# A change to a kernel

A Trainium2 kernel in raw Bass. Each change is traced through the code before it is run; then its result is given, and at the end why.

## The inputs

From the reference program:

~~~python
kernel_name = 'mk_adaln_d2_jaxref_r8_a44b1d'
~~~

The reference program's inputs, by name, type and shape:

~~~text
L0_attn_x: float32 [8, 1024, 128]
L0_attn_W_in: float32 [512, 128]
L0_attn_conv_w: float32 [256, 1, 4]
L0_attn_conv_b: float32 [256]
L0_attn_W_x: float32 [288, 256]
L0_attn_W_dt: float32 [256, 256]
L0_attn_b_dt: float32 [256]
L0_attn_A_log: float32 [256, 16]
L0_attn_D: float32 [256]
L0_attn_W_out: float32 [128, 256]
L0_attn_ln_g: float32 [128]
L0_attn_ln_b: float32 [128]
L0_ffn_w1_w: float32 [512, 128]
L0_ffn_w1_s: float32 [512]
L0_ffn_w2_w: float32 [512, 128]
L0_ffn_w2_s: float32 [512]
L0_ffn_h1_w: float32 [512, 512]
L0_ffn_h1_s: float32 [512]
L0_ffn_h2_w: float32 [512, 512]
L0_ffn_h2_s: float32 [512]
L0_ffn_w3_w: float32 [128, 512]
L0_ffn_w3_s: float32 [128]
L0_c: float32 [8, 128]
L0_wmod: float32 [128, 768]
L1_attn_W_in: float32 [128, 128]
L1_attn_ln_g: float32 [128]
L1_attn_ln_b: float32 [128]
L1_attn_W_gate: float32 [32, 128]
L1_attn_b_gate: float32 [32]
L1_attn_eig_raw: float32 [16]
L1_attn_W_out: float32 [128, 128]
L1_ffn_Wg: float32 [8, 128]
L1_ffn_bg: float32 [8]
L1_ffn_W1: float32 [8, 64, 128]
L1_ffn_W2: float32 [8, 128, 64]
L1_c: float32 [8, 128]
L1_wmod: float32 [128, 768]
~~~

## The kernel

This version passes the check below. Parts that the changes do not touch are left out, as marked.

~~~python
from contextlib import ExitStack
import concourse.bass as bass
from concourse import mybir
F32 = mybir.dt.float32
BF16 = mybir.dt.bfloat16
U32 = mybir.dt.uint32
ALU = mybir.AluOpType
ACT = mybir.ActivationFunctionType
P = 128
BATCH, L = 8, 1024
NT = L // P
HALF = 512
TH = HALF // P
DI = 256
ND = DI // P
NS = 16
TAPS = 4
HID = 512
NM = HID // P
# ... lines 20 to 37 left out
    V_COLS += _n
(SA0, CA0, G_LN, G_LB, SB0, CB0, G_FFN, SA1, CA1, G_ATT, SB1, CB1, G_MOE) = range(13)
# ... lines 40 to 85 stand in the diff
        used += cost
        plan[SLOTS[at]].append(stage)
# ... lines 88 to 108 stand in the diff
            h = at[0] if at else 0
# ... lines 110 to 135 stand in the diff
tanh_a tanh_b alpha a_shift cp cp_abs b_in bg_in c_in c_last q aq hout xpc xph q0
lg top idx gap tg wts one g_split gs exp_g gx""".split()
def build(nc, x, wts, vecs, pre, cmod, wmod, out):
    with ExitStack() as ctx:
        def sb(name, shape, dt=F32):
            return ctx.enter_context(nc.sbuf_tensor(name, shape, dt))
        def ps(name, shape):
            return ctx.enter_context(nc.psum_tensor(name, shape, F32))
        s = {n: ctx.enter_context(nc.semaphore("s_" + n)) for n in SEMS}
# ... lines 145 to 162 left out
        cur = sb("cur", [P, NVEC])
        cur_r = sb("cur_r", [P, NVEC])
        stat = sb("stat", [P, NT, 6])
        aggr = sb("aggr", [P, NT, 2])
# ... lines 167 to 174 stand in the diff
        b_hi = sb("b_hi", [P, 2, NT, NS], BF16)
        b_sb = sb("b_sb", [SPLIT * NS, L], BF16)
        b_spread = sb("b_spread", [P, 2, L])
        da = sb("da", [P, RING, L])
        hst = sb("hst", [P, RING, L])
        acc = sb("acc", [P, NT, DI])
        ycm = sb("ycm", [P, ND + 1, L])
        xpad = hst[:, :, :].rearrange("p a b -> p (a b)")[:, 0:2 * (L + 4)].rearrange("p (d t) -> p d t", d=2)
# ... lines 183 to 188 stand in the diff
        raggr = sb("raggr", [P, NT, 2])
        rrstd = sb("rrstd", [P, NT])
        rvar = sb("rvar", [P, NT])
        hc = sb("hc", [P, L])
        rows = sb("rows", [P, 2, P])
        w3g = sb("w3g", [P, NM, P])
        wog = sb("wog", [P, P])
        w2g = sb("w2g", [P, NM, P])
# ... lines 197 to 201 left out
        diag = hid[:, 3, 0:5 * P].rearrange("p (i c) -> p i c", c=P)
        rec = sb("rec", [P, L])
        xpc, al, ash, bb = hid[:, 0, :], hid[:, 1, :], hid[:, 2, :], hid[:, 3, :]
# ... lines 205 to 209 left out
        gap = sb("gap", [P, NT, 2])
# ... lines 211 to 217 left out
        def w(name, n, at=0):
            return W[:, W_AT[name] + at:W_AT[name] + at + n]
        def v(name, i=0, n=1):
            return V[:, V_AT[name] + i:V_AT[name] + i + n]
        def half(ap, h):
            return ap[:, h * HALF:(h + 1) * HALF]
# ... lines 224 to 234 left out
        with nc.Block() as block:
            @block.sync
            def _(sp):
# ... lines 238 to 246 left out
            def _(pool):
# ... lines 248 to 258 left out
            def _(act):
# ... lines 260 to 265 left out
            def _(pe):
# ... lines 267 to 277 left out
            def _(dve):
# ... lines 279 to 307 left out
                    link(nc.vector.tensor_scalar(vec[:, :, i], mod[:, m, :], 1.0, None, ALU.add))
                for i, g, col in ((G_LN, 0, v("ln_g")), (G_LB, 0, v("ln_b")), (G_FFN, 1, v("w3_s"))):
# ... lines 310 to 318 stand in the diff
                return bank[k]
            def take(pe, name):
                k, _, reader, count = banks[name]
                if reader:
                    pe.wait_ge(s[reader], count)
                return bank[k]
            def filled(ins, name):
                ins.then_inc(bank_full[banks[name][0]], 1)
# ... lines 327 to 345 stand in the diff
                    def turn(name, src, sem, count):
                        pe.wait_ge(sem, count)
                        o = take(pe, name)
# ... lines 349 to 369 stand in the diff
                                for h in range(2):
                                    o = take(pe, ("dt", m, h))
# ... lines 372 to 391 left out
                    def scan(t):
                        n, c = t // 2, t % 2
                        if n + 3 < NS:
                            i = 2 * (n + 3) + c
                            if i == 0:
                                pe.wait_ge(s["b_sb"], 2)
                            else:
                                pe.wait_ge(s["b_spread"], i)
                            nc.tensor.matmul(bspr[:], sel_b[:, n + 3, :], half(b_sb[:], c), start=True,
                                             stop=True).then_inc(s["b_full"], 1)
                        if 0 <= n < NS:
                            pe.wait_ge(s["h_done"], 2 * n + 2)
                            if n >= 1:
                                pe.wait_ge(s["acc"], TH * (2 * n - 1 + c))
                            for jj in range(TH):
                                for d in range(ND):
                                    at = (c * TH + jj) * P
# ... lines 409 to 414 stand in the diff
                            pe.wait_ge(s["diag"], 5)
                            for name, a, n in (("rows0", 0, 4), ("rows1", 4, 1)):
# ... lines 417 to 421 left out
                        elif kind == "mix":
                            h = stage[1]
                            o = take(pe, stage)
                            for jj in range(TH):
                                t = (h * TH + jj) * P
                                for k in range(ND + 1):
                                    rhs = w("w_out", P, k * P) if k < ND else ident[:]
                                    last = nc.tensor.matmul(o[:, jj * P:(jj + 1) * P], ycm[:, k, t:t + P], rhs,
                                                            start=(k == 0), stop=(k == ND))
# ... lines 431 to 440 stand in the diff
                                       (part, h, m))
                        elif kind in ("hidden1", "hidden2"):
                            h, m = stage[1:]
                            wt, src, sem = ("h1", h0, s["h0"]) if kind == "hidden1" else ("h2", g1, s["g1"])
                            o = take(pe, stage)
                            for k in range(NM):
                                if m == 0:
                                    pe.wait_ge(sem, NM * h + k + 1)
# ... lines 449 to 451 left out
                        elif kind == "down":
                            h = stage[1]
                            pe.wait_ge(s["g2"], NM * (h + 1))
                            pe.wait_ge(s["w3g"], 1)
                            o = take(pe, stage)
                            for jj in range(TH):
                                for k in range(NM):
                                    last = nc.tensor.matmul(o[:, jj * P:(jj + 1) * P], g2[:, k, jj * P:(jj + 1) * P],
                                                            w3g[:, k, :], start=(k == 0), stop=(k == NM - 1))
# ... lines 461 to 467 stand in the diff
                                last = nc.tensor.matmul(o[:, jj * P:(jj + 1) * P], hc[:, t:t + P], w("b_in", P),
                                                        start=True, stop=True)
                            filled(last, stage)
                        elif kind == "gates":
                            pe.wait_ge(s["xpc"], 2)
                            for h in range(2):
                                for i, part in enumerate(("alpha", "beta")):
                                    o = take(pe, (part, h))
                                    filled(nc.tensor.matmul(o[:], w("b_gate", P, i * P), half(xpc, h), start=True,
                                                            stop=True), (part, h))
                        elif kind == "att_out":
                            pe.wait_ge(s["hout"], 1)
                            pe.wait_ge(s["wog"], 1)
                            h = stage[1]
                            o = take(pe, stage)
                            for jj in range(TH):
                                t = (h * TH + jj) * P
                                last = nc.tensor.matmul(o[:, jj * P:(jj + 1) * P], rec[:, t:t + P], wog[:],
# ... lines 486 to 492 stand in the diff
                                                        w("e_gate", EXPERTS), start=True, stop=True)
                            filled(last, "logits")
# ... lines 495 to 502 left out
                        elif kind == "expert":
# ... lines 504 to 509 left out
                            filled(nc.tensor.matmul(o[:], sel_g[:, 2 * m:2 * m + 2, :].rearrange("p a b -> p (a b)"),
                                                    half(g_sb[:], h), start=True, stop=True), ("exp_g", h, m))
                        elif kind == "combine":
                            h = stage[1]
                            pe.wait_ge(s["gx"], NM * (h + 1))
                            pe.wait_ge(s["w2g"], 1)
                            o = take(pe, stage)
                            for jj in range(TH):
                                for k in range(NM):
# ... lines 519 to 525 stand in the diff
                                o = take(pe, ("y_t", d, h))
                                for jj in range(TH):
# ... lines 528 to 550 stand in the diff
                            for d in range(ND):
                                for h in range(2):
                                    o = full(act, ("xs", d, h))
# ... lines 554 to 564 stand in the diff
                                                 bias=v("conv_b", d)).then_inc(s["u"], 1)
                        if k == 5:
# ... lines 567 to 578 left out
                        elif k == 7:
                            for h in range(2):
                                o = full(act, ("b_t", h))
                                nc.scalar.activation(half(b_sb[:], h), o[0:SPLIT * NS, :], ACT.Copy).then_inc(
                                    s["b_sb"], 1)
                    def scan(t):
                        n, c = t // 2, t % 2
                        if n + 3 < NS:
                            m = n + 3
                            act.wait_ge(s["b_full"], 2 * m + c + 1)
                            if m >= 2:
                                act.wait_ge(s["dbu"], 2 * m - 2)
                            nc.scalar.activation(half(b_spread[:, m % 2, :], c), bspr[:], ACT.Copy).then_inc(
                                s["b_spread"], 1)
                        if t % EXPS == 0:
                            for i in range(t + 4, min(t + 4 + EXPS, 2 * NS)):
                                act.wait_ge(s["delta"], 2)
                                if i >= RING:
# ... lines 597 to 603 stand in the diff
                        if kind == "turn":
                            n, h = stage[1:]
                            o = full(act, stage)
                            if n == 3:
                                nc.scalar.activation(half(xpc, h), o[:], ACT.Identity, bias=v("l_b"),
                                                     scale=v("l_g")).then_inc(s["xpc"], 1)
                            else:
                                bias, scale = {1: (SB0, CB0), 2: (SA1, CA1), 4: (SB1, CB1)}[n]
                                nc.scalar.activation(half(hc[:], h), o[:], ACT.Identity, bias=cur_r[:, bias:bias + 1],
                                                     scale=cur_r[:, scale:scale + 1]).then_inc(s["hc"], 1)
                        elif kind == "gated":
                            h, m = stage[1:]
                            o = full(act, ("gated_a", h, m))
                            if NM * h + m:
                                act.wait_ge(s["h0"], NM * h + m)
                            nc.scalar.activation(ga[:], o[:], ACT.Silu, scale=v("w1_s", m)).then_inc(s["gate_a"], 1)
                        elif kind in ("hidden1", "hidden2"):
                            h, m = stage[1:]
                            dst, col, sem = (g1, "h1_s", s["g1"]) if kind == "hidden1" else (g2, "h2_s", s["g2"])
                            o = full(act, stage)
                            nc.scalar.activation(dst[:, m, :], o[:], ACT.Gelu, scale=v(col, m)).then_inc(sem, 1)
                        elif kind == "gates":
                            for h in range(2):
                                for i, (part, dst, sem) in enumerate((("alpha", al, s["tanh_a"]), ("beta", bb, s["tanh_b"]))):
# ... lines 628 to 633 left out
                        elif stage == ("route", 1):
                            act.wait_ge(s["gap"], 1)
                            nc.scalar.activation(gap[:, :, 0:1], gap[:, :, 0:1], ACT.Tanh, scale=0.5).then_inc(s["tg"], 1)
                        elif stage == ("route", 3):
                            for h in range(2):
                                o = full(act, ("g_t", h))
                                nc.scalar.activation(half(g_sb[:], h), o[0:SPLIT * EXPERTS, :], ACT.Copy).then_inc(s["gs"], 1)
                        elif kind == "expert":
# ... lines 642 to 656 stand in the diff
                        j = slice(h * TH, (h + 1) * TH)
                        pool.wait_ge(s_ag, 8 * n + 4 * (h + 1))
                        nc.gpsimd.tensor_scalar(vr[:, j], ag[:, j, 1], EPS, None, ALU.add).then_inc(s_vr, 1)
                        pool.wait_ge(s_vr, 2 * n + h + 1)
                        nc.gpsimd.tensor_tensor(rs[:, j], vr[:, j], mhalf[:, j], ALU.pow).then_inc(s_rs, 1)
                    def mixer_in(k):
                        if k == 0:
                            for h in range(2):
                                inv_std(0, h, aggr, var, rstd, s["p_aggr"], s["p_var"], s["p_rstd"])
                        elif k == 7:
                            for d in range(ND):
                                pool.wait_ge(s["delta"], d + 1)
                                nc.gpsimd.tensor_tensor(du[:, d, :], delta[:, d, :], u[:, d, :], ALU.mult).then_inc(
                                    s["du"], 1)
                            pool.wait_ge(s["du"], 2)
                    def scan(t):
                        n, c = t // 2, t % 2
                        if 0 <= n + 2 < NS:
                            i = 2 * (n + 2) + c
                            pool.wait_ge(s["b_spread"], 2 * (n + 2) + 2)
                            if i >= RING:
# ... lines 678 to 695 stand in the diff
                        for jj in range(TH):
                            nc.vector.bn_stats(st[:, h * TH + jj, :], src(jj)).then_inc(s_st, 1)
                        dve.wait_ge(s_st, 8 * n + 4 * (h + 1))
                        for jj in range(TH):
                            nc.vector.bn_aggr(ag[:, h * TH + jj, :], st[:, h * TH + jj, :]).then_inc(s_ag, 1)
                    def normalize(n, h, src, ag, rs, dst, s_ag, s_rs, s_nm):
                        dve.wait_ge(s_ag, 8 * n + 4 * (h + 1))
                        dve.wait_ge(s_rs, 2 * n + h + 1)
                        for jj in range(TH):
                            j = h * TH + jj
                            nc.vector.tensor_scalar(dst[:, j, :], src(jj), ag[:, j, 0:1], rs[:, j:j + 1], ALU.subtract,
                                                    ALU.mult).then_inc(s_nm, 1)
                    def norm_source(n, h):
                        if n in (0, 3):
                            o = full(dve, ("mix" if n == 0 else "proj", h))
                            return lambda jj: o[:, jj * P:(jj + 1) * P]
# ... lines 712 to 718 stand in the diff
                        nc.vector.tensor_copy(cur_r[:], vec[:, bass.ds(b - 1, 1), :].rearrange("p o n -> p (o n)")
                                              ).then_inc(s["cur_r"], 1)
                        dve.wait_ge(s["cur_r"], 1)
                        for i, col in enumerate((G_LN, G_LB, G_FFN, G_ATT, G_MOE)):
                            nc.vector.tensor_scalar(diag[:, i, :], ident[:], cur_r[:, col:col + 1], None,
                                                    ALU.mult).then_inc(s["diag"], 1)
                        o = full(dve, "rows0")
                        nc.vector.tensor_copy(rows[:].rearrange("p a c -> p (a c)"), o[:, 0:2 * P]).then_inc(
                            s["rows"], 1)
                        nc.vector.tensor_tensor(w3g[:], w("w3", NM * P).rearrange("p (k c) -> p k c", k=NM),
                                                o[:, None, 2 * P:3 * P].to_broadcast([P, NM, P]), ALU.mult
                                                ).then_inc(s["w3g"], 1)
                        nc.vector.tensor_tensor(wog[:], w("b_out", P), o[:, 3 * P:4 * P], ALU.mult).then_inc(
                            s["wog"], 1)
                        o = full(dve, "rows1")
                        nc.vector.tensor_tensor(w2g[:], w("e2", NM * P).rearrange("p (k c) -> p k c", k=NM),
# ... lines 735 to 745 stand in the diff
                        dve.wait_ge(s["x_g2"], 1)
                        nc.vector.tensor_tensor(xr[:], xr[:], rn[:], ALU.add).then_inc(s["x_upd"], 1)
# ... lines 748 to 754 left out
                    def mixer_in(k):
                        if k == 0:
                            nc.vector.tensor_copy(cur[:], vec[:, bass.ds(b, 1), :].rearrange("p o n -> p (o n)")
                                                  ).then_inc(s["cur"], 1)
# ... lines 759 to 765 left out
                        elif k in (3, 4):
# ... lines 767 to 769 left out
                            for i in range(TAPS):
# ... lines 771 to 773 left out
                                else:
                                    dve.wait_ge(s["conv"], TAPS * d + i)
                                    ins = nc.vector.scalar_tensor_tensor(out=u[:, d, :], in0=xpad[:, d, i:i + L],
# ... lines 777 to 789 left out
                    def scan(t):
# ... lines 791 to 797 left out
                        if t >= 1:
# ... lines 799 to 802 left out
                            else:
                                dve.wait_ge(s["acc"], TH * (2 * n - 1 + c))
                            for jj in range(TH):
# ... lines 806 to 809 left out
                                else:
                                    ins = nc.vector.scalar_tensor_tensor(out=acc[:, j, :], in0=ht[c][:, jj, :],
# ... lines 812 to 814 left out
                    def rest(stage):
                        kind = stage[0]
                        if kind == "rows":
                            rows_out()
                        elif kind == "mixed":
# ... lines 820 to 831 stand in the diff
                            dve.wait_ge(s["gate_a"], NM * h + m + 1)
# ... lines 833 to 839 stand in the diff
                                                    ALU.add).then_inc(s["alpha"], 1)
                            dve.wait_ge(s["alpha"], 1)
                            nc.vector.tensor_copy(ash[:, 1:L], al[:, 0:L - 1]).then_inc(s["a_shift"], 1)
                            dve.wait_ge(s["a_shift"], 1)
                            nc.vector.memset(ash[:, 0:L:CHUNK], 0.0).then_inc(s["a_shift"], 1)
# ... lines 845 to 906 left out
                        elif kind == "weigh":
                            h, m = stage[2:]
# ... lines 909 to 915 stand in the diff
                                o = full(dve, ("y_t", d, h))
                                i = 2 * d + h + 1
                                nc.vector.scalar_tensor_tensor(out=half(ycm[:, d, :], h), in0=half(u[:, d, :], h),
                                                               scalar=v("d", d), in1=o[:], op0=ALU.mult,
                                                               op1=ALU.add).then_inc(s["y_sum"], 1)
# ... lines 921 to 941 stand in the diff
    from concourse.bass_utils import run_bass_kernel_spmd
# ... lines 943 to 974 left out
~~~

## The check

Each version is built for the chip and then run in the instruction-level simulator with its race detector on. The run must end, and the outputs must be finite and agree with the reference within bounds. A version can fail by a data race, a semaphore race, a deadlock, NaN or inf, wrong values, a read of memory that it has not written, or a refusal by the build. The simulator fills memory that was never written with NaN and refuses most reads of bytes that still belong to an earlier tile.

## Change 1, to the kernel above

~~~diff
--- before.py
+++ after.py
@@ -40,46 +40,44 @@
 NVEC = 13
 RING = 6
 EXPS = 4
-STEPS_IN = 8
 TICKS = range(-6, 2 * NS + 1)
-SLOTS = [("in", k) for k in range(STEPS_IN)] + [("scan", t) for t in TICKS] + [("out", 0)]
-IN_ROOM = 4.5
-SCAN_ROOM = 2.45
-def rest_stages():
-    out = [(("rows",), 1, 0)]
-    out += [(("mix", h), 2.6, 0) for h in range(2)]
-    out += [((kind, 0, h), 0, 0) for h in range(2) for kind in ("stat", "rstd")]
-    out += [(("apply", 0, 0), 0, 1), (("apply", 0, 1), 0, 0), (("mixed",), 0, 0)]
-    out += [((kind, 1, h), 0, 0) for h in range(2) for kind in ("stat", "rstd")]
-    out += [((kind, 1, h), c, g) for h in range(2) for kind, c, g in (("apply", 0, 1 - h), ("turn", 0.4, 0))]
-    for h in range(2):
-        out += [(("gated", h, m), 1.7, m == 0) for m in range(NM)]
-        out += [(("hidden1", h, m), 3.4, m == 0) for m in range(NM)]
-        if h == 1:
-            out += [(("stat", 2, 0), 0, 0), (("rstd", 2, 0), 0, 0), (("apply", 2, 0), 0, 1), (("turn", 2, 0), 0.4, 0)]
-        out += [(("hidden2", h, m), 3.4, m == 0) for m in range(NM)]
-        out += [(("down", h), 3.4, 1)]
-    out += [(("stat", 2, 1), 0, 1), (("rstd", 2, 1), 0, 0), (("apply", 2, 1), 0, 1), (("turn", 2, 1), 0.4, 0)]
-    out += [(("proj", h), 0.8, 0) for h in range(2)]
-    out += [((kind, 3, h), 0, 1 if (kind, h) == ("stat", 0) else 0) for h in range(2) for kind in ("stat", "rstd")]
-    out += [((kind, 3, h), c, g) for h in range(2) for kind, c, g in (("apply", 0, 1 - h), ("turn", 0.4, 0))]
+Z_TICK = 27
+IN_STEPS = [0, None, 1, 2, None, 3, None, 4, None, 5, None, None, 6, None, 7, None]
+SLOTS = [("in", i) for i in range(len(IN_STEPS))] + [("scan", t) for t in TICKS] + [("out", 0)]
+IN_ROOM = 2.0
+SCAN_ROOM = 2.35
+def norm_stages(n):
+    out = [((kind, n, h), 0, (kind, h) == ("stat", 0)) for h in range(2) for kind in ("stat", "rstd")]
+    return out + [((kind, n, h), c, g) for h in range(2) for kind, c, g in (("apply", 0, 1 - h), ("turn", 0.4, 0))]
+def block1_stages():
+    out = norm_stages(2) + [(("proj", h), 0.8, 0) for h in range(2)] + norm_stages(3)
     out += [(("gates",), 3.4, 0)] + [(("recur", k), 0, 1) for k in range(5)]
-    out += [(("att_out", h), 0.8, 0) for h in range(2)]
-    out += [((kind, 4, h), 0, 1 if (kind, h) == ("stat", 0) else 0) for h in range(2) for kind in ("stat", "rstd")]
-    out += [((kind, 4, h), c, g) for h in range(2) for kind, c, g in (("apply", 0, 1 - h), ("turn", 0.4, 0))]
+    out += [(("att_out", h), 0.8, 1 - h) for h in range(2)] + norm_stages(4)
     out += [(("route", 0), 0.8, 0), (("route", 1), 0, 1), (("route", 2), 0, 1), (("route", 3), 0.8, 0)]
     for h in range(2):
         out += [(("expert", h, m), 1.1, m == 0) for m in range(NM)]
         out += [(("combine", h), 3.4, 1)]
     return out
+def block0_stages():
+    out = [(("rows",), 1, 1)]
+    out += [(("mix", h), 2.6, 0) for h in range(2)]
+    out += [((kind, 0, h), 0, 0) for h in range(2) for kind in ("stat", "rstd")]
+    out += [(("apply", 0, 0), 0, 1), (("apply", 0, 1), 0, 0), (("mixed",), 0, 0)] + norm_stages(1)
+    for h in range(2):
+        out += [(("gated", h, m), 1.7, m == 0) for m in range(NM)]
+        out += [(("hidden1", h, m), 3.4, m == 0) for m in range(NM)]
+        out += [(("hidden2", h, m), 3.4, m == 0) for m in range(NM)]
+        out += [(("down", h), 3.4, 1)]
+    return out
 LATER = {"gated": "gate", "down": "add", "att_out": "add", "expert": "weigh", "combine": "add"}
-def rest_plan(overlap):
+def rest_plan(do_ffn, do_block1):
     plan = {slot: [] for slot in SLOTS}
     late = {slot: [] for slot in SLOTS}
-    at, room, used = 0, IN_ROOM, 0
-    for stage, cost, gap in rest_stages():
+    at, used = 0, 0
+    rooms = [IN_ROOM if slot[0] == "in" else SCAN_ROOM for slot in SLOTS]
+    for stage, cost, gap in block1_stages() * do_block1 + block0_stages() * do_ffn:
         at += gap
-        while overlap and used > sum(IN_ROOM if k < STEPS_IN else SCAN_ROOM for k in range(at + 1)):
+        while used > sum(rooms[:at + 1]):
             at += 1
         if at >= len(SLOTS) - 1:
             raise ValueError(f"no slot left at {stage}")
@@ -88,21 +86,25 @@
         if stage[0] in LATER:
             late[SLOTS[at + 1]].append((LATER[stage[0]],) + stage)
     return {slot: late[slot] + plan[slot] for slot in SLOTS}
-def bank_plan(do_scan, do_rest, plan):
+def rest_counts(do_block1):
+    if do_block1:
+        return {2: 0, 3: 1, 4: 2, 0: 3, 1: 4}, {2: 0, 4: 2, 1: 4}, 4
+    return {0: 0, 1: 1}, {1: 0}, 0
+def bank_plan(do_scan, do_block1, plan):
     uses = []
+    norm_at, turned_at, x_at = rest_counts(do_block1)
     for slot in SLOTS:
         if do_scan:
             uses += {
                 ("in", 1): [(("in_t", h), "hcm", h + 1) for h in range(2)],
                 ("in", 2): [(("xs", d, h), "xs_sb", 2 * d + h + 1) for d in range(ND) for h in range(2)],
-                ("in", 3): [(("z", 0, h), "z", h + 1) for h in range(2)],
-                ("in", 4): [(("z", 1, h), "z", h + 3) for h in range(2)],
+                ("scan", Z_TICK): [(("z", d, h), "z", 2 * d + h + 1) for d in range(ND) for h in range(2)],
                 ("in", 5): [(("dt", d, h), "abs_dt", 2 * d + h + 1) for d in range(ND) for h in range(2)]
                 + [("bc", "c_sb", 1)],
                 ("in", 7): [(("b_t", 0), "b_sb", 1), (("b_t", 1), "b_sb", 2)],
                 ("out", 0): [(("y_t", d, h), "y_sum", 2 * d + h + 1) for d in range(ND) for h in range(2)],
-            }.get(slot, [])
-        for stage in plan[slot] if do_rest else ():
+            }.get((slot[0], IN_STEPS[slot[1]]) if slot[0] == "in" else slot, [])
+        for stage in plan[slot]:
             kind, *at = stage
             if kind in LATER.values():
                 continue
@@ -110,26 +112,26 @@
             i = NM * h + at[1] + 1 if len(at) == 2 else 0
             if kind == "turn":
                 n, h = at
-                uses += [(stage, "xpc", h + 1) if n == 3 else (stage, "hc", {1: 0, 2: 2, 4: 4}[n] + h + 1)]
+                uses += [(stage, "xpc", h + 1) if n == 3 else (stage, "hc", turned_at[n] + h + 1)]
             elif kind == "route":
                 uses += {0: [("logits", "lg", 1)], 3: [(("g_t", 0), "gs", 1), (("g_t", 1), "gs", 2)]}.get(h, [])
             else:
                 uses += {
                     "rows": [("rows0", "wog", 1), ("rows1", "w2g", 1)],
-                    "mix": [(stage, "r_norm", 4 * (h + 1))],
+                    "mix": [(stage, "r_norm", 8 * norm_at[0] + 4 * (h + 1))],
                     "gated": [(("gated_a", *at), "gate_a", i), (("gated_b", *at), "h0", i)],
                     "hidden1": [(stage, "g1", i)],
                     "hidden2": [(stage, "g2", i)],
-                    "down": [(stage, "x_upd", 2 + h)],
-                    "proj": [(stage, "r_norm", 24 + 4 * (h + 1))],
+                    "down": [(stage, "x_upd", x_at + 2 + h)],
+                    "proj": [(stage, "r_norm", 8 * norm_at.get(3, 0) + 4 * (h + 1))],
                     "gates": [((part, x), sem, x + 1) for x in range(2)
                               for part, sem in (("alpha", "tanh_a"), ("beta", "tanh_b"))],
-                    "att_out": [(stage, "x_upd", 4 + h)],
+                    "att_out": [(stage, "x_upd", 1 + h)],
                     "expert": [(("exp_h", *at), "exp_g", i), (("exp_g", *at), "gx", i)],
-                    "combine": [(stage, "x_upd", 6 + h)],
+                    "combine": [(stage, "x_upd", 3 + h)],
                 }.get(kind, [])
     return {name: (i % 3, i // 3, *(uses[i - 3][1:] if i >= 3 else (None, 0))) for i, (name, _, _) in enumerate(uses)}
-SEMS = """x_in cur cur_r rest_x_in diag rows w3g wog w2g stored
+SEMS = """res x_in cur cur_r rest_x_in diag rows w3g wog w2g stored
 p_stat p_aggr p_var p_rstd p_norm hcm pad xs_sb conv u z relu_dt abs_dt exp_dt ln_dt delta du bc_split b_sb c_sb
 b_full b_spread da dbu h_done ht_full acc y_sum y
 r_stat r_aggr r_var r_rstd r_norm on_g x_g2 x_upd hc gate_a h0 g1 g2
@@ -167,8 +169,9 @@
         rstd = sb("rstd", [P, NT])
         var = sb("var", [P, NT])
         u = sb("u", [P, ND, L])
-        zs = sb("zs", [P, ND, L])
+        hcm = sb("hcm", [P, L])
         delta = sb("delta", [P, ND, L])
+        zs = delta
         du = sb("du", [P, ND, L])
         c_tok = sb("c_tok", [P, NT, NS])
         b_tok = sb("b_tok", [P, NT, SPLIT * NS])
@@ -183,6 +186,7 @@
         soft = da[:, 0:2, :]
         xt = da[:, 2, :].rearrange("p (j c) -> p j c", c=P)
         xn = da[:, 3, :].rearrange("p (j c) -> p j c", c=P)
+        xq = sb("xq", [P, NT, P])
         xr = sb("xr", [P, NT, P])
         rn = sb("rn", [P, NT, P])
         rstat = sb("rstat", [P, NT, 6])
@@ -310,9 +314,10 @@
                     link(nc.vector.tensor_scalar(vec[:, :, i], mag[:, g, :], col, None, ALU.mult))
                 link(nc.vector.tensor_scalar(vec[:, :, G_ATT], mag[:, 2, :], 0.5, None, ALU.mult))
                 link(nc.vector.tensor_scalar(vec[:, :, G_MOE], mag[:, 3, :], 2.0, None, ALU.mult))
-        def body(do_scan, do_rest, load_next, b):
-            plan = rest_plan(do_scan)
-            banks = bank_plan(do_scan, do_rest, plan)
+        def body(do_scan, do_ffn, do_block1, load_next, b):
+            plan = rest_plan(do_ffn, do_block1)
+            banks = bank_plan(do_scan, do_block1, plan)
+            norm_at, turned_at, x_at = rest_counts(do_block1)
             def full(eng, name):
                 k, n, _, _ = banks[name]
                 eng.wait_ge(bank_full[k], n + 1)
@@ -327,19 +332,18 @@
             with nc.Block() as block:
                 @block.sync
                 def _(sp):
-                    if do_rest:
-                        sp.dma_start(xr[:], x[bass.ds(b - 1, 1)].rearrange("o (j p) c -> p (o j) c", p=P)).then_inc(
+                    if do_ffn:
+                        sp.dma_start(xq[:], x[bass.ds(b - 1, 1)].rearrange("o (j p) c -> p (o j) c", p=P)).then_inc(
                             s["rest_x_in"], 16)
+                    if do_block1:
+                        sp.wait_ge(s["x_upd"], 4)
+                        sp.dma_start(out[bass.ds(b - 2, 1)].rearrange("o (j p) c -> p (o j) c", p=P), xr[:]).then_inc(
+                            s["stored"], 16)
+                        sp.wait_ge(s["stored"], 16)
                     if load_next:
                         sp.wait_ge(s["h_done"], 2 * NS)
                         sp.dma_start(xt, x[bass.ds(b + 1, 1)].rearrange("o (j p) c -> p (o j) c", p=P)).then_inc(
                             s["x_in"], 16)
-                    if do_rest:
-                        sp.wait_ge(s["x_upd"], 7)
-                        sp.dma_start(out[bass.ds(b - 1, 1)].rearrange("o (j p) c -> p (o j) c", p=P), xr[:]).then_inc(
-                            s["stored"], 16)
-                        sp.wait_ge(s["stored"], 16)
-                    if load_next:
                         sp.wait_ge(s["x_in"], 16)
                 @block.tensor
                 def _(pe):
@@ -349,21 +353,19 @@
                         for jj in range(TH):
                             last = nc.tensor.transpose(o[:, jj * P:(jj + 1) * P], src(jj), ident[:])
                         filled(last, name)
+                    def project(part, at):
+                        for d in range(ND):
+                            for h in range(2):
+                                o = take(pe, (part, d, h))
+                                filled(nc.tensor.matmul(o[:], w("w_in", P, at + d * P), half(hcm[:], h), start=True,
+                                                        stop=True), (part, d, h))
                     def mixer_in(k):
                         if k == 1:
                             for h in range(2):
                                 turn(("in_t", h), lambda jj: xn[:, h * TH + jj, :], s["p_norm"], 4 * (h + 1))
-                        elif k in (2, 3, 4):
-                            if k == 2:
-                                pe.wait_ge(s["hcm"], 2)
-                            uses = [("xs", d, h) for d in range(ND) for h in range(2)] if k == 2 else \
-                                [("z", k - 3, h) for h in range(2)]
-                            for name in uses:
-                                part, d, h = name
-                                at = (DI if part == "z" else 0) + d * P
-                                o = take(pe, name)
-                                filled(nc.tensor.matmul(o[:], w("w_in", P, at), half(ycm[:, ND, :], h), start=True,
-                                                        stop=True), name)
+                        elif k == 2:
+                            pe.wait_ge(s["hcm"], 2)
+                            project("xs", 0)
                         elif k == 5:
                             pe.wait_ge(s["u"], 2)
                             for m in range(ND):
@@ -409,6 +411,8 @@
                                     last = nc.tensor.transpose(ht[c][:, jj, d * P:(d + 1) * P],
                                                                hst[:, (2 * n + d) % RING, at:at + P], ident[:])
                             last.then_inc(s["ht_full"], 1)
+                        if t == Z_TICK:
+                            project("z", DI)
                     def rest(stage):
                         kind = stage[0]
                         if kind == "rows":
@@ -431,10 +435,11 @@
                             filled(last, stage)
                         elif kind == "turn":
                             n, h = stage[1:]
-                            turn(stage, lambda jj: rn[:, h * TH + jj, :], s["r_norm"], 8 * n + 4 * (h + 1))
+                            turn(stage, lambda jj: rn[:, h * TH + jj, :], s["r_norm"],
+                                 8 * norm_at[n] + 4 * (h + 1))
                         elif kind == "gated":
                             h, m = stage[1:]
-                            pe.wait_ge(s["hc"], 1 + h)
+                            pe.wait_ge(s["hc"], turned_at[1] + 1 + h)
                             for part, wt in (("gated_a", "w1"), ("gated_b", "w2")):
                                 o = take(pe, (part, h, m))
                                 filled(nc.tensor.matmul(o[:], w(wt, P, m * P), half(hc[:], h), start=True, stop=True),
@@ -461,7 +466,7 @@
                             filled(last, stage)
                         elif kind == "proj":
                             h = stage[1]
-                            pe.wait_ge(s["hc"], 3 + h)
+                            pe.wait_ge(s["hc"], 1 + h)
                             o = take(pe, stage)
                             for jj in range(TH):
                                 t = (h * TH + jj) * P
@@ -486,7 +491,7 @@
                                                         start=True, stop=True)
                             filled(last, stage)
                         elif stage == ("route", 0):
-                            pe.wait_ge(s["hc"], 6)
+                            pe.wait_ge(s["hc"], 4)
                             o = take(pe, "logits")
                             for j in range(NT):
                                 last = nc.tensor.matmul(o[:, j * EXPERTS:(j + 1) * EXPERTS], hc[:, j * P:(j + 1) * P],
@@ -519,7 +524,7 @@
                                     last = nc.tensor.matmul(o[:, jj * P:(jj + 1) * P], h0[:, k, jj * P:(jj + 1) * P],
                                                             w2g[:, k, :], start=(k == 0), stop=(k == NM - 1))
                             filled(last, stage)
-                    def mixer_end(_):
+                    def mixer_end():
                         pe.wait_ge(s["acc"], NT * NS)
                         for d in range(ND):
                             for h in range(2):
@@ -528,23 +533,24 @@
                                     last = nc.tensor.transpose(o[:, jj * P:(jj + 1) * P],
                                                                acc[:, h * TH + jj, d * P:(d + 1) * P], ident[:])
                                 filled(last, ("y_t", d, h))
-                    for slot in SLOTS:
+                    for slot, k in SLOTS:
                         if do_scan:
-                            step = {"in": mixer_in, "scan": scan, "out": mixer_end}[slot[0]]
-                            step(slot[1])
-                        if do_rest:
-                            for stage in plan[slot]:
-                                rest(stage)
+                            if slot == "in":
+                                mixer_in(IN_STEPS[k])
+                            elif slot == "scan":
+                                scan(k)
+                            else:
+                                mixer_end()
+                        for stage in plan[slot, k]:
+                            rest(stage)
                 @block.scalar
                 def _(act):
                     def mixer_in(k):
                         if k == 1:
                             act.wait_ge(s["cur"], 1)
-                            if do_rest:
-                                full(act, ("mix", 1))
                             for h in range(2):
                                 o = full(act, ("in_t", h))
-                                nc.scalar.activation(half(ycm[:, ND, :], h), o[:], ACT.Identity,
+                                nc.scalar.activation(half(hcm[:], h), o[:], ACT.Identity,
                                                      bias=cur[:, SA0:SA0 + 1],
                                                      scale=cur[:, CA0:CA0 + 1]).then_inc(s["hcm"], 1)
                         elif k == 2:
@@ -554,11 +560,7 @@
                                     at = TAPS - 1 + h * HALF
                                     nc.scalar.activation(xpad[:, d, at:at + HALF], o[:], ACT.Copy).then_inc(
                                         s["xs_sb"], 1)
-                        elif k in (3, 4):
-                            for h in range(2):
-                                o = full(act, ("z", k - 3, h))
-                                nc.scalar.activation(half(zs[:, k - 3, :], h), o[:], ACT.Silu).then_inc(s["z"], 1)
-                        if k in (4, 5):
+                        elif k in (4, 5):
                             d = k - 4
                             act.wait_ge(s["conv"], TAPS * (d + 1))
                             nc.scalar.activation(u[:, d, :], u[:, d, :], ACT.Silu,
@@ -597,7 +599,13 @@
                                     act.wait_ge(s["h_done"], i - RING + 1)
                                 nc.scalar.activation(da[:, i % RING, :], delta[:, i % 2, :], ACT.Exp,
                                                      scale=neg_a[:, i % 2, i // 2:i // 2 + 1]).then_inc(s["da"], 1)
-                    def mixer_end(_):
+                        if t == Z_TICK:
+                            act.wait_ge(s["da"], 2 * NS)
+                            for d in range(ND):
+                                for h in range(2):
+                                    o = full(act, ("z", d, h))
+                                    nc.scalar.activation(half(zs[:, d, :], h), o[:], ACT.Silu).then_inc(s["z"], 1)
+                    def mixer_end():
                         pass
                     def rest(stage):
                         kind = stage[0]
@@ -642,15 +650,18 @@
                             h, m = stage[1:]
                             o = full(act, ("exp_h", h, m))
                             if h == 1 and m == 0:
-                                act.wait_ge(s["x_upd"], 6)
+                                act.wait_ge(s["x_upd"], 3)
                             nc.scalar.activation(h0[:, m, :], o[:], ACT.Gelu).then_inc(s["exp_g"], 1)
-                    for slot in SLOTS:
+                    for slot, k in SLOTS:
                         if do_scan:
-                            step = {"in": mixer_in, "scan": scan, "out": mixer_end}[slot[0]]
-                            step(slot[1])
-                        if do_rest:
-                            for stage in plan[slot]:
-                                rest(stage)
+                            if slot == "in":
+                                mixer_in(IN_STEPS[k])
+                            elif slot == "scan":
+                                scan(k)
+                            else:
+                                mixer_end()
+                        for stage in plan[slot, k]:
+                            rest(stage)
                 @block.gpsimd
                 def _(pool):
                     def inv_std(n, h, ag, vr, rs, s_ag, s_vr, s_rs):
@@ -678,18 +689,24 @@
                                 pool.wait_ge(s["ht_full"], 2 * ((i - RING) // 2) + 2)
                             nc.gpsimd.tensor_tensor(hst[:, i % RING, :], du[:, c, :], b_spread[:, (n + 2) % 2, :],
                                                     ALU.mult).then_inc(s["dbu"], 1)
-                    def mixer_end(_):
-                        pass
+                    def mixer_end():
+                        if do_ffn:
+                            full(pool, ("mix", 1))
+                        nc.gpsimd.tensor_copy(ycm[:, ND, :], hcm[:]).then_inc(s["res"], 1)
                     def rest(stage):
                         if stage[0] == "rstd":
-                            inv_std(*stage[1:], raggr, rvar, rrstd, s["r_aggr"], s["r_var"], s["r_rstd"])
-                    for slot in SLOTS:
+                            n, h = stage[1:]
+                            inv_std(norm_at[n], h, raggr, rvar, rrstd, s["r_aggr"], s["r_var"], s["r_rstd"])
+                    for slot, k in SLOTS:
                         if do_scan:
-                            step = {"in": mixer_in, "scan": scan, "out": mixer_end}[slot[0]]
-                            step(slot[1])
-                        if do_rest:
-                            for stage in plan[slot]:
-                                rest(stage)
+                            if slot == "in":
+                                mixer_in(IN_STEPS[k])
+                            elif slot == "scan":
+                                scan(k)
+                            else:
+                                mixer_end()
+                        for stage in plan[slot, k]:
+                            rest(stage)
                 @block.vector
                 def _(dve):
                     def statistics(n, h, src, st, ag, s_st, s_ag):
@@ -712,7 +729,8 @@
                         return lambda jj: xr[:, h * TH + jj, :]
                     def add_half(name, h, count):
                         o = full(dve, name)
-                        dve.wait_ge(s["x_upd"], count)
+                        if count:
+                            dve.wait_ge(s["x_upd"], count)
                         xh = xr[:, h * TH:(h + 1) * TH, :].rearrange("p j c -> p (j c)")
                         nc.vector.tensor_tensor(xh, o[:], xh, ALU.add).then_inc(s["x_upd"], 1)
                     def rows_out():
@@ -735,11 +753,13 @@
                                                 o[:, None, 0:P].to_broadcast([P, NM, P]), ALU.mult).then_inc(
                             s["w2g"], 1)
                     def mixed():
+                        if do_block1:
+                            dve.wait_ge(s["stored"], 16)
                         dve.wait_ge(s["rest_x_in"], 16)
                         dve.wait_ge(s["rows"], 1)
-                        nc.vector.tensor_tensor(xr[:], xr[:], rows[:, None, 1, :].to_broadcast([P, NT, P]),
+                        nc.vector.tensor_tensor(xr[:], xq[:], rows[:, None, 1, :].to_broadcast([P, NT, P]),
                                                 ALU.add).then_inc(s["x_g2"], 1)
-                        dve.wait_ge(s["r_norm"], 8)
+                        dve.wait_ge(s["r_norm"], 8 * norm_at[0] + 8)
                         nc.vector.tensor_tensor(rn[:], rn[:], rows[:, None, 0, :].to_broadcast([P, NT, P]),
                                                 ALU.mult).then_inc(s["on_g"], 1)
                         dve.wait_ge(s["on_g"], 1)
@@ -820,12 +840,12 @@
                             mixed()
                         elif kind == "stat":
                             n, h = stage[1:]
-                            if n in (1, 2, 4):
-                                dve.wait_ge(s["x_upd"], {1: 1, 2: 2 + h, 4: 4 + h}[n])
-                            statistics(n, h, norm_source(n, h), rstat, raggr, s["r_stat"], s["r_aggr"])
+                            if n in (1, 4):
+                                dve.wait_ge(s["x_upd"], x_at + 1 if n == 1 else 1 + h)
+                            statistics(norm_at[n], h, norm_source(n, h), rstat, raggr, s["r_stat"], s["r_aggr"])
                         elif kind == "apply":
                             n, h = stage[1:]
-                            normalize(n, h, norm_source(n, h), raggr, rrstd, rn, s["r_aggr"], s["r_rstd"], s["r_norm"])
+                            normalize(norm_at[n], h, norm_source(n, h), raggr, rrstd, rn, s["r_aggr"], s["r_rstd"], s["r_norm"])
                         elif kind == "gate":
                             h, m = stage[2:]
                             o = full(dve, ("gated_b", h, m))
@@ -833,7 +853,8 @@
                             nc.vector.scalar_tensor_tensor(out=h0[:, m, :], in0=o[:], scalar=v("w2_s", m), in1=ga[:],
                                                            op0=ALU.mult, op1=ALU.mult).then_inc(s["h0"], 1)
                         elif kind == "add":
-                            add_half(stage[1:], stage[2], stage[2] + {"down": 1, "att_out": 3, "combine": 5}[stage[1]])
+                            before = {"down": x_at + 1, "att_out": 0, "combine": 2}[stage[1]]
+                            add_half(stage[1:], stage[2], stage[2] + before)
                         elif stage == ("recur", 0):
                             dve.wait_ge(s["tanh_a"], 2)
                             nc.vector.tensor_scalar(al, al, eig_half[:], eig_half[:], ALU.mult,
@@ -909,7 +930,7 @@
                             o = full(dve, ("exp_g", h, m))
                             dve.wait_ge(s["exp_g"], NM * h + m + 1)
                             nc.vector.tensor_tensor(h0[:, m, :], o[:], h0[:, m, :], ALU.mult).then_inc(s["gx"], 1)
-                    def mixer_end(_):
+                    def mixer_end():
                         dve.wait_ge(s["z"], 4)
                         for d in range(ND):
                             for h in range(2):
@@ -921,21 +942,26 @@
                                 dve.wait_ge(s["y_sum"], i)
                                 nc.vector.tensor_tensor(half(ycm[:, d, :], h), half(ycm[:, d, :], h),
                                                         half(zs[:, d, :], h), ALU.mult).then_inc(s["y"], 1)
-                    for slot in SLOTS:
+                    for slot, k in SLOTS:
                         if do_scan:
-                            step = {"in": mixer_in, "scan": scan, "out": mixer_end}[slot[0]]
-                            step(slot[1])
-                        if do_rest:
-                            for stage in plan[slot]:
-                                rest(stage)
+                            if slot == "in":
+                                mixer_in(IN_STEPS[k])
+                            elif slot == "scan":
+                                scan(k)
+                            else:
+                                mixer_end()
+                        for stage in plan[slot, k]:
+                            rest(stage)
             for q in clear:
                 nc.gpsimd.sem_clear(q)
             nc.all_engine_barrier(sem_only=True)
-        body(True, False, True, 0)
-        with nc.Fori(1, BATCH - 1) as b:
-            body(True, True, True, b)
-        body(True, True, False, BATCH - 1)
-        body(False, True, False, BATCH)
+        body(True, False, False, True, 0)
+        body(True, True, False, True, 1)
+        with nc.Fori(2, BATCH - 1) as b:
+            body(True, True, True, True, b)
+        body(True, True, True, False, BATCH - 1)
+        body(False, True, True, False, BATCH)
+        body(False, False, True, False, BATCH + 1)
 def kernel(**inputs):
     import numpy as np
     import concourse.bacc as bacc
~~~

### Trace

1. Hunks in order.
- Planner: `IN_STEPS` has 16 entries, `Z_TICK = 27`, new rooms. `block1_stages()` is now placed before `block0_stages()`.
- `rest_counts`, `bank_plan`: new counts for `r_norm`, `hc` and `x_upd`; the z uses of the three PSUM banks move to scan tick 27.
- `SEMS`: adds `res`.
- Buffers: adds `hcm` and `xq`; `zs = delta`.
- `body` gets `do_ffn` and `do_block1`. SP loads `xq`, stores `xr` to `out[b - 2]`, then prefetches `xt`.
- PE: `project`, z at tick 27, new `hc` counts, a new slot loop.
- ACT: writes `hcm`; z after `da`; expert waits for `x_upd` 3.
- Pool: copies `hcm` to `ycm[:, ND, :]`, and uses new norm indices.
- DVE: conditional wait in `add_half`; `mixed` reads `xq` and waits for `stored`; new `x_upd` counts.
- Driver: bodies 0, 1, the loop from 2, 7, then 8 and 9.

2. Space. `zs` held 2·1024 fp32 values, 8 KiB per partition. `hcm` is 4 KiB and `xq` is 8·128·4 = 4 KiB. The net growth is zero.

3. Does the planner run out of slots? Room is 16·2.0 + 39·2.35 = 123.65. Block 1 costs 2.4 (six turns) + 1.6 + 3.4 + 1.6 + 1.6 + 8.8 + 6.8 = 26.2. Block 0 costs 1 + 5.2 + 0.8 + 13.6 + 27.2 + 27.2 + 6.8 = 81.8. The total of 108 is reached near slot 48 of 56, and the gaps of block 1 are absorbed early. `ValueError` is not reached.

4. Is `delta` still read when z overwrites it? The Exp reads for `i = 28..31` are issued at tick 24, and ACT at 27 does `act.wait_ge(s["da"], 2 * NS)`, so all 32 are done. Pool's `du` product reads `delta` too. Each late `da` needs `h_done`, whose scan needs `dbu`, which Pool issues after `pool.wait_ge(s["du"], 2)`. Ordered.

5. Can z at tick 27 lock the banks? Bank uses are listed with z ahead of `plan[("scan", 27)]`, and PE runs `scan(27)` before its stages. Earlier uses come from slots up to 26, with readers in slot 26 or in the late list of 27. The late readers are DVE's, after its `scan(27)`. PE has issued the tick-27 transposes before `project`, so DVE's scan input does not depend on z. ACT consumes z in the order that PE fills it. No cycle is visible, although DVE's scan waits are partly left out.

6. `hcm` and `ycm`. Pool's copy is SBUF to SBUF, legal for GpSimd. `full(pool, ("mix", 1))` puts it after the mix matmuls that read the old residual. The write of `hcm` precedes it through `hcm` ≥ 2 on PE, then the input chain to `b_spread`, for which Pool waits. The next body's mix is behind the body boundary, as the `y` writes already are.

7. `x_upd` in a full body. `att_out` adds wait for 0 and 1 and reach 1, 2; `combine` adds wait for 2 and 3 and reach 3, 4. SP stores at 4. `mixed` waits for `stored` 16, then brings it to 5; `down` adds wait for 5 and 6 and reach 6, 7. Bank readers `1 + h`, `3 + h`, `x_at + 2 + h` agree. With `do_block1` false, `x_at = 0` gives 1, 2, 3. The counts hold.

8. Among the data handed from one body to the next: `cur_r`, `wog` and `w2g`. In body 1 `rows_out` computes them from `vec[b - 1]`, image 0. In body 2 block 1 handles image `b - 2` = 0, so the values left by body 1 are the right ones. These data are sound. Do the waits beside them still fit?

9. PE at `att_out`, in printed lines that no hunk alters: `pe.wait_ge(s["hout"], 1)` then `pe.wait_ge(s["wog"], 1)`. `combine` likewise keeps `pe.wait_ge(s["w2g"], 1)`. The shown increment of `wog` is in DVE's `rows_out()`, after `nc.vector.tensor_tensor(wog[:], ...)`.

10. Where does `rows_out` stand in body 2? The list is `block1_stages() * do_block1 + block0_stages() * do_ffn`, and `("rows",)` heads block 0. `at` only grows, so `rows` comes after both `att_out` and both `combine` stages on every engine. DVE must first pass `add_half(("att_out", 0), ...)`, which begins with `o = full(dve, name)`, a wait for the bank that PE fills after the `wog` wait.

11. Could `wog` still be 1 from body 1? Each body ends with `for q in clear: nc.gpsimd.sem_clear(q)` and a barrier. The definition of `clear` is left out. The counts are per body, though: `("rows0", "wog", 1)` is a bank reader in every body that has a `rows` stage, and its take in each old loop trip would pass on a stale value if `wog` stayed set. `x_upd`, `r_norm` and `hc` also restart from zero. That supports `wog` being cleared, so it enters body 2 as 0.

12. Trace of body 2. Block 1 passes norm 2, proj, norm 3, gates and the recurrence; `hout` reaches 1. PE stops at `wog >= 1` with the value 0. DVE scans may advance until they need PE's transposes, then stop, or DVE stops at the `att_out` add. `rows_out` is never reached. Nothing else shown increments `wog`. Body 9, `body(False, False, True, False, BATCH + 1)`, has no `rows` stage at all, so there the wait has no producer even on paper.

13. Is there an earlier failure? Body 0 has no rest stages. Body 1 has `do_block1` false, with `rows` first and no `att_out`; its waits match. `diag` lies over `bb` in `hid[:, 3]`, but in full bodies its write is behind the combine add on DVE, and it is not reached in body 2.

14. Weighing. The riskiest new aliasing, `zs = delta`, is closed by the wait for `da` at 32. The retained waits for `wog` and `w2g` now stand before their only shown producer in the same body, which blocks PE and then DVE on every schedule. The one reservation is the unseen `clear` list. The forecast is a deadlock in body 2, at the first `att_out`.

Verdict before the run: it deadlocks (chance of passing: 7 in 100).

### Result

The version deadlocked.

~~~text
DeadlockException: Deadlock detected!
simulate(): machine quiescent with 24 timeline(s) still parked — deadlock:
  core 0 I-3320: parked on SemWait { wait: SyncWait { sync_type: semaphore, id: 108, ant_name: Some("s_wog"), wait_mode: sem_ge_imm, wait_value: Some(1), wait_reg: None }, receive_overhead_ns: 12 }
  core 0 I-4139: parked on SemWait { wait: SyncWait { sync_type: semaphore, id: 182, ant_name: Some("bank_full2"), wait_mode: sem_ge_imm, wait_value: Some(8), wait_reg: None }, receive_overhead_ns: 8 }
  core 0 I-4446: parked on SemWait { wait: SyncWait { sync_type: semaphore, id: 141, ant_name: Some("s_r_aggr"), wait_mode: sem_ge_imm, wait_value: Some(20), wait_reg: None }, receive_overhead_ns: 35 }
[cut]
~~~

## Trying a fix

Steps 9 to 12 found this: PE is parked on `s_wog` >= 1 at `att_out`, before `rows_out`. Its `wog` comes from the preceding body, behind the barrier, so that wait must go; `combine` carries the same slip with `w2g`. Body 9 rules out moving `rows` earlier.

~~~diff
--- before.py
+++ after.py
@@ -483,5 +483,4 @@
                         elif kind == "att_out":
                             pe.wait_ge(s["hout"], 1)
-                            pe.wait_ge(s["wog"], 1)
                             h = stage[1]
                             o = take(pe, stage)
@@ -518,5 +517,4 @@
                             h = stage[1]
                             pe.wait_ge(s["gx"], NM * (h + 1))
-                            pe.wait_ge(s["w2g"], 1)
                             o = take(pe, stage)
                             for jj in range(TH):
~~~

PE can now fill the `att_out` and `combine` banks from the weights left by the preceding body. The next `rows_out` overwrites them only after DVE's last combine add, whose bank wait follows PE's reads. `wog` and `w2g` still count as bank readers after `rows`. The risks are that the body boundary does not order those writes for the race detector, and that full bodies, never completed so far, hide a bank cycle or a wrong count in left-out lines. Chance of passing: 82 in 100.

The patched version passed the check.

With the message on `s_wog`, the run confirms that the kept waits were the fault, though the failing run never reached the one for `w2g`. It also bears out the order of `rows_out` behind the block 1 adds; it did not test the `w2g` edit alone, and the patched version was not run on a chip. The patch cures the fault and gives up no overlap and no part of the change. The order from the `wog` and `w2g` writes to their readers is now carried by PE's own bank waits in the preceding body, where `take` waits for both counts after `rows`, and by the body boundary.

## Why change 1 failed

The deciding rule comes from the code: a wait must not stand ahead of its only increment when that increment depends on work that the waiting engine does behind that wait. A chip would be harmed too (not run): the Trainium skill's page "Debugging Trainium Hangs" lists an unsatisfiable set of semaphore waits as a cause of kernel hangs. In the passing kernel `rows` led the stage list, so the increment came first.

The trace in hindsight. The forecast was right. Steps 9 and 10 decided it. The recount agrees: 26.2 + 81.8 = 108 against 123.65 of room, and block 1's `x_upd` ends at 4. Step 11 rested on the left-out `clear` list; the wait for `s_wog` >= 1, still parked after body 1 had raised it, settles that the count did not carry over from the earlier body. Step 5 left part of DVE's scan unseen; the patched version's pass, with the z code unchanged, speaks for its finding. Step 12's point about the last body, which has no `rows`, was not reached in the failing run, because body 2 runs before it and stops at the same wait; the patched version ran that body without either wait.

To carry over. When a change moves a producer stage behind its consumers so that they use the previous body's data, look for waits left on the producer's per-body semaphore, and check that each body still makes the increment and that the increment does not depend on work that the waiting engine does behind that wait.
